# A change to a kernel

A Trainium2 kernel in raw Bass. Each change is traced through the code before it is run; then its result is given, and at the end why.

## The inputs

From the reference program:

~~~python
kernel_name = 'mk_flamingo_gated_d1_seqx_r4_5d6da5'
~~~

The reference program's inputs, by name, type and shape:

~~~text
x: float32 [4, 1024, 256]
ctx_1024: float32 [4, 154, 256]
g_xattn: float32 [1]
g_ffn: float32 [1]
L0_xattn_Wk: float32 [256, 256]
L0_xattn_Wv: float32 [256, 256]
L0_xattn_Wq: float32 [256, 256]
L0_xattn_Wo: float32 [256, 256]
L0_xattn_p_params: float32 [16, 9]
L0_ffn_gate_w: float32 [8, 256]
L0_ffn_correction_bias: float32 [8]
L0_ffn_Wg: float32 [8, 256, 128]
L0_ffn_Wu: float32 [8, 256, 128]
L0_ffn_Wd: float32 [8, 128, 256]
L0_ffn_Wg_s: float32 [256, 128]
L0_ffn_Wu_s: float32 [256, 128]
L0_ffn_Wd_s: float32 [128, 256]
~~~

## The kernel

This version passes the check below. Parts that the changes do not touch are left out, as marked.

~~~python
from contextlib import ExitStack
import concourse.bass as bass
import numpy as np
from concourse import mybir
F32 = mybir.dt.float32
F32R = mybir.dt.float32r
ALU = mybir.AluOpType
ACT = mybir.ActivationFunctionType
AX_X = mybir.AxisListType.X
# ... lines 10 to 19 stand in the diff
HALF = 512
NSTK = H // 2
PAIR = 2 * KL
SW = PAIR + 2 * DIST
# ... lines 24 to 26 left out
NEG = -1e30
# ... lines 28 to 64 left out
def attention(nc, outer, ctx, x1, tg, t):
    def sb(name, shape, dt=F32, where=ctx):
        return where.enter_context(nc.sbuf_tensor(name, shape, dt))
    def sem(name):
        return outer.enter_context(nc.semaphore(name))
    TU = NT // 2
    gates = sb("gates", [P, 2], where=outer)
    wo = sb("wo", [P, 2, D], where=outer)
    va = sb("va", [P, H, 32], where=outer)
    vb = sb("vb", [P, NG, 4, 32], where=outer)
    ex = sb("ex", [P, 2, 5, HALF], where=outer)
# ... lines 76 to 84 left out
    def con(name, p0=0, p1=P):
        lo, hi = CONST[name]
        return cst[p0:p1, lo:hi]
# ... lines 88 to 91 left out
    idr, cmask = sb("idr", [P, P], F32R), sb("cmask", [P, P], F32R)
    ctxb = sb("ctxb", [P, C, KPAD])
    stats, mv = sb("stats", [P, TU, 6]), sb("mv", [P, TU, 2])
    veps, rstd = sb("veps", [P, TU]), sb("rstd", [P, TU])
    km = sb("km", [96, NSTK, SW], F32R)
    ks = sb("ks", [P, NSTK, PAIR], F32R)
# ... lines 98 to 108 stand in the diff
    raws = (raw_first, raw)
    wq = raw[:, 0, :].rearrange("p (c d) -> p c d", c=C)
    den_d = nc.dram_tensor("den_d", (4, NG * HALF), F32).ap()
    rden_d = nc.dram_tensor("rden_d", (4, NG * HALF), F32).ap()
    W = [ctx.enter_context(nc.psum_tensor(f"work{i}", [P, HALF], F32)) for i in range(2)]
    SM = ctx.enter_context(nc.psum_tensor("smax", [P, 3, HALF], F32))
    STP = ctx.enter_context(nc.psum_tensor("sT", [P, 2, HALF], F32))
    ST = [STP[:, i, :] for i in range(2)]
    MAX_BANKS = [SM[:, i, :] for i in range(3)]
    M_START = MAX_BANKS + ST
    OT = ctx.enter_context(nc.psum_tensor("oT", [P, HALF], F32))
    x_in, w_in, c_in = [sem(f"x_in{i}") for i in range(B)], sem("w_in"), sem("ctx_in")
    wk_in, kv_in, x_first = sem("wk_in"), sem("wv_wo_in"), sem("x_first_half_in")
    const_set, pool_set, wq_set, rel_set = sem("const_set"), sem("pool_set"), sem("wq_set"), sem("rel_set")
    rel_step = sem("rel_step")
    waited = sem("waited")
    g_set = sem("g_set")
    stat_s, mv_s, veps_s, rstd_s, xn_s = sem("stat"), sem("mv"), sem("veps"), sem("rstd"), sem("xn")
    xT_ps, xT_hi, work_free = sem("xT_ps"), sem("xT_hi"), sem("work_free")
    k_ps, kp_s, kh_s, kl_s, v_ps = sem("k_ps"), sem("kp"), sem("k_hi"), sem("k_lo"), sem("v_ps")
    kh_first = sem("k_hi_first_batch")
# ... lines 130 to 138 stand in the diff
    at_s, y_ps = sem("at"), sem("y_ps")
    NI = 20
    NW0, NWORK = 13, 18
    FIRST_USE, K_USE, X_USE, V_USE, Q_USE, M_USE, Y_USE = (0, 11), 0, (3, 11), 5, (6, 13), (8, 15), (9, 16)
# ... lines 143 to 171 stand in the diff
    def batches(eng, unit):
# ... lines 173 to 184 left out
    def sync(sp, load_weights):
        for dst, src in ((cst[:], t["cst"][:, 0:NKEPT]), (raw[:, 1, 0:2 * P], t["cst"][:, NKEPT:NKEPT + 2 * P])):
            sp.dma_start(dst, src).then_inc(w_in, 16)
        sp.dma_start(x1[:, 0:TU, :], t["x"][0][:, 0:TU, :]).then_inc(x_first, 16)
        for dst, src in ((raw[:, 0, :], t["wq"].rearrange("p c d -> p (c d)")), (rel[:], t["rel"]), (gates[:], t["gates"])):
# ... lines 190 to 198 left out
        def q_stack(h, part):
            n = slice(h * HALF, (h + 1) * HALF)
            for r, src in enumerate((qh, ql, qh)):
                for i in (2 * part, 2 * part + 1):
                    sp.dma_start(qs[32 * r:32 * r + 32, i::4, n].bitcast(F32),
                                 src[32 * i:32 * i + 32, :, :].bitcast(F32)).then_inc(qs_in[h][part], 16)
# ... lines 205 to 215 stand in the diff
            sp.dma_start(den_d.rearrange("j (g n) -> j g n", g=NG), kept[HD::32, :, :]).then_inc(den_out, 16)
# ... lines 217 to 228 left out
        def unit(b, h, carry, ahead):
# ... lines 230 to 241 left out
            if h == 1 and ahead:
                sp.wait_ge(kl_s, 2 * (b + 2))
                sp.nop().then_inc(waited, 1)
# ... lines 245 to 254 stand in the diff
                sp.wait_ge(st_ps, NI * u + 15)
# ... lines 256 to 264 left out
        for part in range(2):
            q_stack(0, part)
        sp.wait_ge(v_ps, 1)
        sp.wait_ge(kl_s, 2)
# ... lines 269 to 275 stand in the diff
        batches(sp, unit)
        divisors(2 * B - 1, 1)
# ... lines 278 to 285 stand in the diff
            nc.gpsimd.tensor_tensor(veps[:], mv[:, :, 1], con("eps"), ALU.add).then_inc(veps_s, 1)
            pool.wait_ge(veps_s, u + 1)
            nc.gpsimd.tensor_tensor(rstd[:], veps[:], con("mhalf"), ALU.pow).then_inc(rstd_s, 1)
        def divide(u, h):
            pool.wait_ge(rden_in, 128 * (u + 1))
            pool.wait_ge(shift_in, 64 * (u + 1))
            pool.nop().then_inc(waited, 1)
            for g in range(2):
                nc.gpsimd.tensor_tensor(at[:, g, :], raws[h][:, g, :], at[:, g, :], ALU.mult).then_inc(at_s, 1)
        def short_chunk(b):
# ... lines 296 to 302 stand in the diff
            pool.wait_ge(work_free, use + 1)
            pool.nop().then_inc(waited, 1)
            nc.gpsimd.tensor_copy(va[:, :, 0:HD], vs[:, 0:D].rearrange("p (h d) -> p h d", h=H)).then_inc(v_s, 1)
            strip = con("strip").unsqueeze(1).unsqueeze(3).broadcast_to([P, NG, 4, HD])
# ... lines 307 to 350 stand in the diff
                rstd_of(u + 2)
# ... lines 352 to 361 stand in the diff
        rstd_of(1)
        short_chunk(0)
        values(7)
        near(0, True)
        batches(pool, unit)
        return lambda: divide(2 * B - 1, 1)
    def scalar(act):
# ... lines 369 to 372 left out
        def constants_late():
            nc.scalar.copy(cmask[:], raw[:, 1, P:2 * P]).then_inc(const_set, 1)
            act.wait_ge(rel_set, 3)
            for r, src in enumerate((relh, relh, rell)):
                nc.scalar.copy(km[32 * r:32 * r + 32, :, PAIR:SW],
# ... lines 378 to 384 stand in the diff
                               con("head", 96, 128).rearrange("p (s j) -> p s j", j=2)[:, par::2, :].unsqueeze(3)
                               .broadcast_to([32, NG, 2, K1])).then_inc(const_set, 1)
            nc.scalar.copy(ks[96:128, :, :].rearrange("p s (j k) -> p s j k", j=2),
                           con("head", 96, 128).rearrange("p (s j) -> p s j", j=2).unsqueeze(3)
                           .broadcast_to([32, NSTK, 2, KL])).then_inc(const_set, 1)
        def x_hi(u, use, chunks=range(C)):
            for c in chunks:
                act.wait_ge(xT_ps, 2 * u + c + 1)
                nc.scalar.copy(xth[:, c, :], W[(use + c) % 2][:]).then_inc(xT_hi, 1)
# ... lines 394 to 405 stand in the diff
            for j in range(2):
                nc.scalar.mul(km[:, stk, j * KL:(j + 1) * KL], kp[:, stk, :], con("odd", 0, 96)[:, j:j + 1])\
                    .then_inc(kh_first, 1)
        def q_out(u, use, chunks=range(C)):
# ... lines 410 to 421 stand in the diff
                act.wait_ge(at_s, 2 * (u - 1))
            nc.scalar.copy(raws[h][:, g, :], OT[:]).then_inc(raw_s, 1)
        def unit(b, h, carry, ahead):
# ... lines 425 to 435 stand in the diff
                    x_hi(u + 2, NW0 + X_USE[h], (i - 6,))
                if i == 11 and ahead:
                    for part in range(2):
# ... lines 439 to 450 stand in the diff
                    k_hi(b + 1, (i - 14,))
# ... lines 452 to 454 left out
        constants_late()
# ... lines 456 to 471 stand in the diff
        last_one.then_inc(pool_set, 1)
        def tile_stats(b, h, tiles=range(TU)):
            for i in tiles:
                nc.vector.bn_stats(stats[:, i, :], x1[:, b * NT + TU * h + i, :]).then_inc(stat_s, 1)
# ... lines 476 to 489 left out
        def x_lo(u, use, chunks=range(C)):
# ... lines 491 to 494 left out
        def q_lo(u, use, chunks=range(C)):
            for c in chunks:
                dve.wait_ge(q_hi, 2 * u + c + 1)
                nc.vector.tensor_tensor(ql[:, c, :], W[(use + c) % 2][:], qh[:, c, :], ALU.subtract)\
                    .then_inc(work_free, 1)
# ... lines 500 to 512 left out
        def k_lo_first(part):
            stk = slice(K_PARTS[part].start, K_PARTS[part].stop)
# ... lines 515 to 517 left out
                done = nc.vector.scalar_tensor_tensor(lo, kp[64:96, stk, :], con("odd", 64, 96)[:, j:j + 1], lo,
                                                      ALU.mult, ALU.subtract)
                if part == 2:
                    done.then_inc(kl_s, 1)
        def k_lo(b, heads):
            for j in heads:
                lo = km[64:96, :, j * KL:(j + 1) * KL]
                dve.wait_ge(kh_s, 2 * (b - 1) + j + 1)
                nc.vector.scalar_tensor_tensor(lo, kp[64:96, :, :], con("odd", 64, 96)[:, j:j + 1], lo,
                                               ALU.mult, ALU.subtract).then_inc(kl_s, 1)
# ... lines 528 to 575 stand in the diff
                .then_inc(nmh_s, 1)
            dve.wait_ge(nmh_s, 2 * b + h + 1)
            nc.vector.scalar_tensor_tensor(nm[:, r, H:2 * H], mx[:, r, :], -1.0, nm[:, r, 0:H],
# ... lines 579 to 589 stand in the diff
            dve.wait_ge(den_in, 16 * (u + 1))
            nc.vector.reciprocal(dent[:], dent[:]).then_inc(rden_s, 1)
        def residual(b, h, pr, use):
            dve.wait_ge(y_ps, 2 * (2 * b + h) + pr + 1)
            tile = b * NT + TU * h + 2 * pr
            xs = x1[:, bass.ds(tile, 2), :]
            nc.vector.scalar_tensor_tensor(xs, W[use % 2][:].rearrange("p (t d) -> p t d", t=2), tg[:, 0:1], xs,
                                           ALU.mult, ALU.add).then_inc(work_free, 1)
        def unused(n, b, use):
            dve.wait_ge(work_free, NW0 + NWORK * b + use)
            dve.sem_inc(work_free, n)
# ... lines 601 to 610 stand in the diff
                if i == 2 and ahead:
                    norm_stats(b + 1, h)
                if i in K_READ and ahead and h == 0:
                    part = K_READ.index(i)
                    k_in(b + 1, NW0 + K_USE + part, part)
                if i == 4 and ahead:
# ... lines 617 to 644 stand in the diff
                    if carry:
# ... lines 646 to 657 left out
        for j in range(2):
            nc.vector.tensor_scalar(relm[:, j, :], reld[:], con("odd")[:, j:j + 1], None, ALU.mult)
            last_one = nc.vector.tensor_scalar(relh[:, j, :], reld[:], con("odd")[:, j:j + 1], None, ALU.mult)
# ... lines 661 to 674 left out
        v_in(0, 7, True)
# ... lines 676 to 693 stand in the diff
        batches(dve, unit)
        def last_residual():
            for pr in range(2):
                residual(B - 1, 1, pr, NW0 + pr)
        return lambda: reciprocals(2 * B - 1), last_residual
    def tensor(pe):
        pe.wait_ge(w_in, 5 * 16)
        pe.wait_ge(wq_set, 2)
        ident = idr[:].bitcast(F32)
# ... lines 703 to 706 left out
        START = NWORK - NW0
        def transposes(u, b, use, chunks=range(C)):
            for c in chunks:
# ... lines 710 to 713 left out
                for j in range(TU):
                    last_one = nc.tensor.transpose(w[:, j * P:(j + 1) * P], xn[:, j, c * P:(c + 1) * P], ident)
                last_one.then_inc(xT_ps, 1)
        def keys(b, use_b, use, stacks=range(NSTK)):
            for s in stacks:
# ... lines 719 to 722 left out
                for c in range(C):
                    last_one = nc.tensor.matmul(W[(NW0 + use + part) % 2][0:96, k * KL:(k + 1) * KL], wk[:, c, s, :],
# ... lines 725 to 727 left out
        def values_in(b, use_b, use, parts=range(5)):
            for part in parts:
# ... lines 730 to 732 left out
                w = W[(NW0 + use) % 2]
                j = part - 1
                for c in range(C):
# ... lines 736 to 742 stand in the diff
                    last_one.then_inc(v_ps, 1)
        def queries(use_b, x_use, use, pieces=range(4)):
            for m, c in (divmod(piece, C) for piece in pieces):
                if c == 0:
                    pe.wait_ge(work_free, NW0 + NWORK * use_b + x_use + 2)
                    pe.wait_ge(work_free, NW0 + NWORK * use_b + use + m - 1)
                w = W[(NW0 + use + m) % 2]
                for k, (wa, xa) in enumerate(((wql, xth), (wqh, xtl), (wqh, xth))):
                    last_one = nc.tensor.matmul(w[:], wa[:, c, m * P:(m + 1) * P], xa[:, c, :],
                                                start=(c == 0 and k == 0), stop=(c == C - 1 and k == 2))
# ... lines 753 to 784 stand in the diff
            u = 2 * b + h
            g, i = divmod(step, 5)
            if not (start and step < 2):
                pe.wait_ge(exp_s, NI * u + step - 1)
# ... lines 789 to 820 stand in the diff
            pe.wait_ge(exp_s, NI * u + 5 * g + 4 + short)
            if not short:
                if not (start and g == 0):
                    pe.wait_ge(raw_s, NG * u + g)
# ... lines 825 to 834 stand in the diff
        def project(b, h, pr, use_b, use):
            pe.wait_ge(at_s, 2 * (2 * b + h + 1))
            w = work(use_b, use)
            for k in range(2):
                j = 2 * pr + k
                for g in range(2):
                    last_one = nc.tensor.matmul(w[:, k * D:(k + 1) * D], at[:, g, j * P:(j + 1) * P], wo[:, g, :],
                                                start=(g == 0), stop=(g == 1))
            last_one.then_inc(y_ps, 1)
        def unit(b, h, carry, ahead):
            u = 2 * b + h
            start = h == 0 and not carry
            for i in range(NI):
# ... lines 848 to 860 left out
                if i in (8, 9) and ahead and h == 0:
# ... lines 862 to 871 stand in the diff
        pe.wait_ge(wk_in, 16)
        keys(0, -1, START + 4)
# ... lines 874 to 895 stand in the diff
            values(B - 1, 1, NG - 1, short)
        def finish():
            for pr in range(2):
# ... lines 899 to 901 left out
def experts(nc, ctx, x1, tg, t, out, attend):
    (attend_sync, attend_gpsimd, attend_scalar, attend_vector, attend_tensor, scores_done, exp_done, raw_done,
     residual_done) = attend
    def sb(name, shape, dt=F32):
        return ctx.enter_context(nc.sbuf_tensor(name, shape, dt))
    def sem(name):
        return ctx.enter_context(nc.semaphore(name))
# ... lines 909 to 911 left out
    XW = 2 * C * I + D
    wx = sb("wx", [P, NE1, XW])
    cst = sb("cst2", [P, NCONST])
    def con(name, p0=0, p1=P):
        lo, hi = CONST[name]
        return cst[p0:p1, lo:hi]
# ... lines 918 to 926 left out
    rows = sb("rows", [32 + E, HALF])
# ... lines 928 to 940 left out
    R = 3
    sg = sb("sg", [P, R, HALF])
    hh, hl = sb("hh", [P, R, HALF], F32R), sb("hl", [P, R, HALF], F32R)
    def bank(name):
        return ctx.enter_context(nc.psum_tensor(name, [P, HALF], F32))
    PY = [bank("py0"), bank("py1")]
    PG = [bank("pg0"), bank("pg1")]
    PM = bank("pm")
# ... lines 949 to 958 left out
    waited = sem("waited_b")
# ... lines 960 to 1219 left out
        ident = con("ident")
# ... lines 1221 to 1352 left out
~~~

## The check

Each version is built for the chip and then run in the instruction-level simulator with its race detector on. The run must end, and the outputs must be finite and agree with the reference within bounds. A version can fail by a data race, a semaphore race, a deadlock, NaN or inf, wrong values, a read of memory that it has not written, or a refusal by the build. The simulator fills memory that was never written with NaN and refuses most reads of bytes that still belong to an earlier tile.

## Change 1, to the kernel above

~~~diff
--- before.py
+++ after.py
@@ -10,10 +10,12 @@
 P = 128
 B, S, D = 4, 1024, 256
 KL = 154
-K1 = KL - P
 KPAD = 160
 H, HD = 16, 16
 DIST = 4
+KM = P - DIST
+K1 = KL - KM
+ND = 7
 E, I = 8, 128
 NT = S // P
 C = D // P
@@ -98,11 +100,13 @@
     k2 = sb("k2", [P, NSTK, P], F32R)
     qs = sb("qs", [P, NSTK, S], F32R)
     vs = sb("vs", [P, D + 64])
-    sx = sb("sx", [P, 2, NSTK, SW])
-    relc, rotc, relr = sb("relc", [P, H, DIST]), sb("rotc", [P, H, 4, DIST]), sb("relr", [P, H, 4])
-    d0, d1 = sb("d0", [P, H, P]), sb("d1", [P, H, 32])
-    kp = d0[0:96, :, :].rearrange("p h k -> p (h k)")[:, 0:NSTK * KL].rearrange("p (s k) -> p s k", s=NSTK)
-    tp = sb("tp", [P, H, 32])
+    kp = sb("kp", [96, NSTK, KL])
+    relc, rotc = sb("relc", [P, 2 * H, DIST]), sb("rotc", [P, 2 * H, 4, DIST])
+    relr = sb("relr", [P, 2 * H, 4])
+    relr_h, relr_l = sb("relr_h", [P, 2 * H, 4], F32R), sb("relr_l", [P, 2 * H, 4], F32R)
+    d0 = [sb(f"d0{part}", [P, H, P], F32R) for part in ("h", "l")]
+    d0s = [sb(f"d0s{part}", [P, H, 32], F32R) for part in ("h", "l")]
+    d1 = [sb(f"d1{part}", [P, H, 32], F32R) for part in ("h", "l")]
     mx, nm = sb("mx", [P, NT, H]), sb("nm", [P, NT, 2 * H])
     mt = sb("mt", [2 * H, HALF], F32R)
     raw_first = sb("raw_first", [P, NG, HALF])
@@ -130,9 +134,8 @@
     q_ps, q_hi = sem("q_ps"), sem("q_hi")
     ks_in, k2_s, v_s = [sem(f"ks_in{g}") for g in range(NG)], sem("k2"), sem("v")
     qs_in, ms_in = [[sem(f"qs_in{h}{part}") for part in range(2)] for h in range(2)], sem("ms_in")
-    sm_ps, sx_s, mx_s = sem("scores_ps"), sem("sx"), sem("mx")
-    relc_s, d_s, sadd_s, sub_s = sem("relc"), sem("d"), sem("sadd"), sem("sub")
-    sub0_s = sem("sub0")
+    sm_ps, mx_s = sem("scores_ps"), sem("mx")
+    relc_s, d_s = sem("relc"), sem("d")
     nmh_s, nm_s, mT_ps, mT_s = sem("nm_hi"), sem("nm"), sem("mT_ps"), sem("mT")
     st_ps, exp_s, pv_ps, raw_s = sem("sT_ps"), sem("exp"), sem("pv_ps"), sem("raw")
     shift_in, den_out, den_in, rden_s, rden_out, rden_in = sem("shift_in"), sem("den_out"), sem("den_in"), sem("rden"), sem("rden_out"), sem("rden_in")
@@ -143,29 +146,28 @@
     K_PARTS = (range(0, 3), range(3, 6), range(6, 8))
     K_READ = (3, 4, 5)
     NM = TU * NSTK // 2
-    NEAR = NM
-    ORDER = ((0, 0), (0, 1), (2, 0), (2, 1), (1, 0), (1, 1), (0, 2), (0, 3),
-             (1, 2), (1, 3), (2, 2), (2, 3), (3, 0), (3, 1), (3, 2), (3, 3))
-    SECOND = 6
-    SEEK = ((2, 1, 2, 1, 2, 2, 1, 1, 1, 2, 1), (1, 1, 1, 1, 1, 2, 1, 1, 1, 2, 2, 1, 1))
+    PASS = (((2, 0), (2, 1), (3, 0), None, (3, 1), (2, 2), (2, 3), (3, 2), (3, 3),
+             (1, 0), (1, 1), (1, 2), (1, 3), (0, 0), (0, 1), (0, 2), (0, 3)),
+            ((0, 0), (0, 1), (1, 0), (1, 1), (2, 0), (2, 1), (0, 2), (0, 3),
+             (1, 2), (1, 3), (2, 2), (2, 3), (3, 0), (3, 1), (3, 2), (3, 3)))
+    REL = PASS[0].index(None)
+    SECOND = (REL, 6)
+    SEEK = ((1, 1, 1, 1, 2, 2, 1, 0, 1, 1, 1, 1, 0, 1, 1, 2), (1, 1, 1, 1, 1, 2, 1, 1, 1, 2, 2, 1, 1))
+    M_STEP = (15, 17)
     RING = 3
-    PER_MAX = 3 * NM
-    TILE0, TILE1 = (7, 8, 9, 9), (11, 12, 13)
+    PER_MAX, PER_PASS = 4 * NM, 4 * NM + 2
     def sought(h, step):
         return range(sum(SEEK[h][:step]), sum(SEEK[h][:step + 1]))
     def m_tile(h, p):
-        return TU * h + ORDER[p][0]
-    def m_stacks(p):
-        s = 2 * (0, 2, 1, 3)[ORDER[p][1]]
-        return slice(s, s + 2)
-    def is_near(h, q):
-        return h == 0 and ORDER[q // 2][0] < 2
-    def copied(q):
-        return sum(is_near(0, i) for i in range(q))
+        return TU * h + PASS[h][p][0]
+    def m_stack_of(h, q):
+        return 2 * (0, 2, 1, 3)[PASS[h][q // 2][1]] + q % 2
+    def is_rel(h, q):
+        return PASS[h][q // 2] is None
     def reduced(h, q):
-        return sum(not is_near(h, i) for i in range(q))
-    def near_copied(tile):
-        return copied(2 * max(p for p in range(NM) if ORDER[p][0] == tile) + 2)
+        return sum(not is_rel(h, i) for i in range(q))
+    def first_of(tile):
+        return min(p for p in range(len(PASS[0])) if PASS[0][p] is not None and PASS[0][p][0] == tile)
     def body(unit, b, first=False, last=False):
         unit(b, 0, not first, not last)
         unit(b, 1, True, not last)
@@ -205,11 +207,6 @@
         def k_stack(g):
             sp.dma_start(ks[0:96, 2 * g:2 * g + 2, :].bitcast(F32), km[:, 2 * g:2 * g + 2, 0:PAIR].bitcast(F32))\
                 .then_inc(ks_in[g], 16)
-        def m_stack(b, h):
-            q0 = HALF // 2 if h == 0 else 0
-            sp.wait_ge(mT_s, 2 * b + h + 1)
-            sp.dma_start(qs[96:128, :, h * HALF + q0:(h + 1) * HALF].bitcast(F32),
-                         mt[:, q0:HALF].unsqueeze(1).broadcast_to([32, NSTK, HALF - q0]).bitcast(F32)).then_inc(ms_in, 16)
         def divisors(u, h):
             kept = raws[h]
             sp.wait_ge(raw_s, NG * (u + 1))
@@ -245,10 +242,6 @@
                 for g in range(2):
                     sp.wait_ge(st_ps, NI * u + 5 * (g + 1))
                     k_stack(g)
-            if h == 0:
-                m_stack(b, 1)
-            elif ahead:
-                m_stack(b + 1, 0)
             if ahead:
                 sp.wait_ge(work_free, NW0 + NWORK * b + Q_USE[h] + 2)
                 sp.nop().then_inc(waited, 1)
@@ -269,7 +262,6 @@
         for g in range(NG):
             k_stack(g)
         sp.dma_start(ctxb[:], t["ctx"][1]).then_inc(c_in, 16)
-        m_stack(0, 0)
         sp.wait_ge(work_free, 12)
         for part in range(2):
             q_stack(1, part)
@@ -278,8 +270,9 @@
     def gpsimd(pool):
         nc.gpsimd.memset(va[:], 0.0).then_inc(pool_set, 1)
         nc.gpsimd.memset(vb[:], 0.0).then_inc(pool_set, 1)
-        nc.gpsimd.memset(tp[:], 0.0).then_inc(pool_set, 1)
         nc.gpsimd.memset(k2[:].bitcast(F32), 0.0).then_inc(pool_set, 1)
+        for part, rest in zip(d0s, (NEG, 0.0)):
+            nc.gpsimd.memset(part[:].bitcast(F32), rest).then_inc(pool_set, 1)
         pool.wait_ge(w_in, 5 * 16)
         def rstd_of(u):
             pool.wait_ge(mv_s, TU * (u + 1))
@@ -296,7 +289,7 @@
             pool.wait_ge(kl_s, 2 * (b + 1))
             pool.nop().then_inc(waited, 1)
             for par in range(2):
-                src = km[:, par::2, 0:PAIR].rearrange("p s (j k) -> p s j k", j=2)[:, :, :, P:KL]
+                src = km[:, par::2, 0:PAIR].rearrange("p s (j k) -> p s j k", j=2)[:, :, :, KM:KL]
                 dst = k2[0:96, par::2, :].rearrange("p s (q k) -> p s q k", q=4)[:, :, 2 * par:2 * par + 2, 0:K1]
                 nc.gpsimd.tensor_copy(dst, src).then_inc(k2_s, 1)
         def values(use):
@@ -307,44 +300,43 @@
             nc.gpsimd.tensor_tensor(vb[:, :, :, 0:HD], strip,
                                     vs[:, D:D + 64].rearrange("p (g d) -> p g d", g=NG).unsqueeze(2)
                                     .broadcast_to([P, NG, 4, HD]), ALU.mult).then_inc(v_s, 1)
-        def near(b, start, between=None):
-            for i, (dt, band, width) in enumerate(((d0, "band0", P), (d1, "band1", 32))):
-                n = 6 * b + 3 * i
-                pool.wait_ge(sx_s, NEAR * b + near_copied(i))
-                if i == 0 and not start:
-                    pool.wait_ge(sadd_s, 7 * b)
-                if not (i == 0 and start):
-                    pool.wait_ge(d_s, 4 * b + 2 * i)
-                pool.nop().then_inc(waited, 1)
-                src = sx[:, i, :, PAIR:SW].rearrange("p s (j d) -> p s j d", j=2)
-                nc.gpsimd.tensor_copy(relc[:].rearrange("p (s j) d -> p s j d", j=2), src).then_inc(relc_s, 1)
-                pool.wait_ge(relc_s, 2 * b + i + 1)
-                rot = con("rot").rearrange("p (r d) -> p r d", r=4).unsqueeze(1).broadcast_to([P, H, 4, DIST])
-                nc.gpsimd.tensor_tensor(rotc[:], relc[:].unsqueeze(2).broadcast_to([P, H, 4, DIST]), rot,
-                                        ALU.mult).then_inc(rel_step, 1)
-                pool.wait_ge(rel_step, n + 1)
-                nc.gpsimd.tensor_tensor(rotc[:, :, :, 0:2], rotc[:, :, :, 0:2], rotc[:, :, :, 2:4],
-                                        ALU.add).then_inc(rel_step, 1)
-                pool.wait_ge(rel_step, n + 2)
-                nc.gpsimd.tensor_tensor(relr[:], rotc[:, :, :, 0], rotc[:, :, :, 1], ALU.add).then_inc(rel_step, 1)
-                pool.wait_ge(rel_step, n + 3)
-                for half in (slice(0, H // 2), slice(H // 2, H)) if i == 0 else (slice(0, H),):
-                    heads = half.stop - half.start
-                    nc.gpsimd.tensor_tensor(
-                        dt[:, half, :].rearrange("p h (a r) -> p h a r", r=4),
-                        relr[:, half, :].unsqueeze(2).broadcast_to([P, heads, width // 4, 4]),
-                        con(band).rearrange("p (a r) -> p a r", r=4).unsqueeze(1)
-                        .broadcast_to([P, heads, width // 4, 4]), ALU.mult).then_inc(d_s, 1)
-            pool.wait_ge(d_s, 4 * b + 3)
-            nc.gpsimd.tensor_tensor(d1[:], d1[:], con("causal1").unsqueeze(1).broadcast_to([P, H, 32]),
+        def near(b, start):
+            n = 5 * b
+            pool.wait_ge(relc_s, 2 * (b + 1))
+            if not start:
+                pool.wait_ge(st_ps, NI * (2 * b - 1))
+            pool.nop().then_inc(waited, 1)
+            shape = [P, 2 * H, 4, DIST]
+            rot = con("rot").rearrange("p (r d) -> p r d", r=4).unsqueeze(1).broadcast_to(shape)
+            nc.gpsimd.tensor_tensor(rotc[:], relc[:].unsqueeze(2).broadcast_to(shape), rot, ALU.mult).then_inc(rel_step, 1)
+            pool.wait_ge(rel_step, n + 1)
+            nc.gpsimd.tensor_tensor(rotc[:, :, :, 0:2], rotc[:, :, :, 0:2], rotc[:, :, :, 2:4], ALU.add).then_inc(rel_step, 1)
+            pool.wait_ge(rel_step, n + 2)
+            nc.gpsimd.tensor_tensor(relr[:], rotc[:, :, :, 0], rotc[:, :, :, 1], ALU.add).then_inc(rel_step, 1)
+            pool.wait_ge(rel_step, n + 3)
+            nc.gpsimd.tensor_copy(relr_h[:], relr[:]).then_inc(rel_step, 1)
+            pool.wait_ge(rel_step, n + 4)
+            nc.gpsimd.tensor_tensor(relr_l[:], relr[:], relr_h[:], ALU.subtract).then_inc(rel_step, 1)
+            pool.wait_ge(rel_step, n + 5)
+            def banded(out, part, tile, band, width):
+                nc.gpsimd.tensor_tensor(
+                    out.rearrange("p h (a r) -> p h a r", r=4),
+                    part[:, tile * H:(tile + 1) * H, :].unsqueeze(2).broadcast_to([P, H, width // 4, 4]),
+                    con(band).rearrange("p (a r) -> p a r", r=4).unsqueeze(1).broadcast_to([P, H, width // 4, 4]),
+                    ALU.mult).then_inc(d_s, 1)
+            banded(d1[0][:], relr_h, 1, "band1", 32)
+            pool.wait_ge(d_s, ND * b + 1)
+            nc.gpsimd.tensor_tensor(d1[0][:], d1[0][:], con("causal1").unsqueeze(1).broadcast_to([P, H, 32]),
                                     ALU.add).then_inc(d_s, 1)
-            keys = sx[:, 0, :, 0:PAIR].rearrange("p s (j k) -> p s j k", j=2)[:, :, :, 0:P]
-            largest = mx[:, 0, :].rearrange("p (s j) -> p s j", j=2).unsqueeze(3).broadcast_to([P, NSTK, 2, P])
-            for i, half in enumerate((slice(0, NSTK // 2), slice(NSTK // 2, NSTK))):
-                pool.wait_ge(sadd_s, 7 * b + 3 + i)
-                nc.gpsimd.tensor_tensor(keys[:, half], keys[:, half], largest[:, half], ALU.subtract).then_inc(sub0_s, 1)
-            if between is not None:
-                divide(between, 0)
+            banded(d1[1][:], relr_l, 1, "band1", 32)
+            banded(d0[0][:], relr_h, 0, "band0", P)
+            banded(d0[1][:], relr_l, 0, "band0", P)
+            pool.wait_ge(d_s, ND * b + 4)
+            nc.gpsimd.tensor_tensor(d0s[0][:, :, 0:DIST], d0[0][:, :, KM:P],
+                                    cmask[:, KM:P].bitcast(F32).unsqueeze(1).broadcast_to([P, H, DIST]),
+                                    ALU.add).then_inc(d_s, 1)
+            pool.wait_ge(d_s, ND * b + 5)
+            nc.gpsimd.tensor_copy(d0s[1][:, :, 0:DIST], d0[1][:, :, KM:P]).then_inc(d_s, 1)
         def unit(b, h, carry, ahead):
             u = 2 * b + h
             if ahead:
@@ -352,10 +344,11 @@
             if carry and h == 0:
                 pool.wait_ge(pv_ps, NG * u)
                 values(NW0 + NWORK * (b - 1) + V_USE)
-            if carry and not (h == 1 and ahead):
+            if h == 1 and ahead:
+                near(b + 1, False)
+            if carry:
                 divide(u - 1, 1 - h)
             if h == 1 and ahead:
-                near(b + 1, False, u - 1)
                 pool.wait_ge(st_ps, NI * (u + 1))
                 short_chunk(b + 1)
         rstd_of(0)
@@ -378,7 +371,7 @@
                                src[0:32, :, :].rearrange("p j d -> p (j d)").unsqueeze(1)
                                .broadcast_to([32, NSTK, 2 * DIST])).then_inc(const_set, 1)
         def selectors():
-            act.wait_ge(pool_set, 4)
+            act.wait_ge(pool_set, 3)
             for par in range(2):
                 nc.scalar.copy(k2[96:128, par::2, :].rearrange("p s (q k) -> p s q k", q=4)
                                [:, :, 2 * par:2 * par + 2, 0:K1],
@@ -394,12 +387,12 @@
         def k_hi(b, heads):
             if 0 in heads:
                 act.wait_ge(kp_s, 3 * (b + 1))
-                act.wait_ge(sm_ps, 4 * NM * b)
+                act.wait_ge(sm_ps, PER_PASS * b)
                 act.wait_ge(k2_s, 2 * b)
                 for g in range(NG):
                     act.wait_ge(ks_in[g], 16 * b)
             for j in heads:
-                nc.scalar.mul(km[:, :, j * KL:(j + 1) * KL], kp, con("odd", 0, 96)[:, j:j + 1]).then_inc(kh_s, 1)
+                nc.scalar.mul(km[:, :, j * KL:(j + 1) * KL], kp[:], con("odd", 0, 96)[:, j:j + 1]).then_inc(kh_s, 1)
         def k_hi_first(part):
             stk = slice(K_PARTS[part].start, K_PARTS[part].stop)
             act.wait_ge(kp_s, part + 1)
@@ -410,12 +403,18 @@
             for c in chunks:
                 act.wait_ge(q_ps, 2 * u + c + 1)
                 nc.scalar.copy(qh[:, c, :], W[(use + c) % 2][:]).then_inc(q_hi, 1)
-        def near(b, p, banks=MAX_BANKS):
-            for k in range(2):
-                q = 2 * p + k
-                act.wait_ge(sm_ps, 4 * NM * b + q + 1)
-                nc.scalar.copy(sx[:, m_tile(0, p), m_stacks(p).start + k, :], banks[q % len(banks)][:, 0:SW])\
-                    .then_inc(sx_s, 1)
+        def rel_out(b, banks=MAX_BANKS):
+            if not (isinstance(b, int) and b == 0):
+                act.wait_ge(d_s, ND * b)
+            for tile in range(2):
+                q = 2 * REL + tile
+                act.wait_ge(sm_ps, PER_PASS * b + q + 1)
+                nc.scalar.copy(relc[:, tile * H:(tile + 1) * H, :].rearrange("p h d -> p (h d)"),
+                               banks[q % len(banks)][:, 0:H * DIST]).then_inc(relc_s, 1)
+        def m_stack(b, h):
+            act.wait_ge(mT_s, 2 * b + h + 1)
+            act.dma_start(qs[96:128, :, h * HALF:(h + 1) * HALF].bitcast(F32),
+                          mt[:].unsqueeze(1).broadcast_to([32, NSTK, HALF]).bitcast(F32)).then_inc(ms_in, 16)
         def raw_out(u, h, g):
             act.wait_ge(pv_ps, NG * u + g + 1)
             if not (isinstance(u, int) and u < 2):
@@ -425,11 +424,13 @@
             u = 2 * b + h
             for i in range(NI):
                 g = i // 5
-                q0 = P if h == 0 and i % 5 == 4 else 0
+                rows = KM if i % 5 < 4 else P
+                q0 = KM if h == 0 and i % 5 == 4 else 0
                 if i % 5 == 0 and not (h == 0 and not carry and g < 2):
                     act.wait_ge(pv_ps, NG * u + g - 1)
                 act.wait_ge(st_ps, NI * u + i + 1)
-                nc.scalar.activation(ex[:, g % 2, i % 5, q0:HALF], ST[i % 2][:, q0:HALF], ACT.Exp).then_inc(exp_s, 1)
+                nc.scalar.activation(ex[0:rows, g % 2, i % 5, q0:HALF], ST[i % 2][0:rows, q0:HALF], ACT.Exp)\
+                    .then_inc(exp_s, 1)
                 if i == 4 and carry:
                     raw_out(u - 1, 1 - h, 3)
                 if i in (6, 7) and ahead:
@@ -439,12 +440,10 @@
                         act.wait_ge(qs_in[1 - h][part], 16 * 6 * (b + h + 1))
                 if i in (11, 13) and ahead:
                     q_out(u + 2, NW0 + Q_USE[h], ((i - 11) // 2,))
-                if ahead and h == 1:
-                    if i == 0:
-                        act.wait_ge(sub_s, 3 * (b + 1))
-                    for p in sought(0, i):
-                        if m_tile(0, p) < 2:
-                            near(b + 1, p)
+                if ahead and h == 1 and REL in sought(0, i):
+                    rel_out(b + 1)
+                if i == M_STEP[h] and (h == 0 or ahead):
+                    m_stack(b + h, 1 - h)
                 if i in (9, 14, 19):
                     raw_out(u, h, i // 5 - 1)
                 if ahead and h == 0 and i in (14, 15):
@@ -456,16 +455,15 @@
         for part in range(3):
             k_hi_first(part)
         x_hi(1, 8)
-        for p in range(NM):
-            if m_tile(0, p) < 2:
-                near(0, p, M_START)
+        rel_out(0, M_START)
         for part in range(2):
             act.wait_ge(qs_in[0][part], 16 * 6)
         q_out(1, 10)
+        m_stack(0, 0)
         batches(act, unit)
         raw_out(2 * B - 1, 1, 3)
     def vector(dve):
-        dve.wait_ge(pool_set, 4)
+        dve.wait_ge(pool_set, 2)
         nc.vector.memset(va[:, :, HD:HD + 1], 1.0)
         for j in range(4):
             last_one = nc.vector.memset(vb[32 * j:32 * j + K1, :, j, HD:HD + 1], 1.0)
@@ -528,48 +526,15 @@
         def maximum(b, h, p, banks=MAX_BANKS):
             for k in range(2):
                 q = 2 * p + k
-                stk = m_stacks(p).start + k
-                dve.wait_ge(sm_ps, 2 * NM * (2 * b + h) + q + 1)
+                stk = m_stack_of(h, q)
+                keys = P if h == 0 and m_tile(h, p) == 0 else KL
+                dve.wait_ge(sm_ps, PER_PASS * b + 2 * len(PASS[0]) * h + q + 1)
                 nc.vector.reduce_max(mx[:, m_tile(h, p), 2 * stk:2 * stk + 2],
-                                     banks[q % len(banks)][:, 0:PAIR].rearrange("p (j k) -> p j k", j=2), AX_X)\
-                    .then_inc(mx_s, 1)
-        def by_stack(ap):
-            return ap.rearrange("p (s j) k -> p s j k", j=2)
-        def over(ap, n):
-            return ap.rearrange("p (s j) -> p s j", j=2).unsqueeze(3).broadcast_to([P, NSTK, 2, n])
-        HALVES = (slice(0, NSTK // 2), slice(NSTK // 2, NSTK))
-        def tile0(b, part):
-            half = HALVES[part % 2]
-            keys = sx[:, 0, half, 0:PAIR].rearrange("p s (j k) -> p s j k", j=2)[:, :, :, 0:P]
-            if part < 2:
-                dve.wait_ge(d_s, 4 * b + part + 1)
-                nc.vector.tensor_tensor(keys, keys, by_stack(d0[:])[:, half], ALU.add).then_inc(sadd_s, 1)
-            else:
-                dve.wait_ge(sadd_s, 7 * b + part - 1)
-                nc.vector.reduce_max(mx[:, 0, 2 * half.start:2 * half.stop].rearrange("p (s j) -> p s j", j=2), keys,
-                                     AX_X).then_inc(sadd_s, 1)
-        def tile1(b, part):
-            keys = sx[:, 1, :, 0:PAIR].rearrange("p s (j k) -> p s j k", j=2)
-            if part == 0:
-                dve.wait_ge(d_s, 4 * b + 4)
-                nc.vector.tensor_tensor(keys[:, :, :, P - DIST:KL], keys[:, :, :, P - DIST:KL],
-                                        by_stack(d1[:, :, 0:K1 + DIST]), ALU.add).then_inc(sadd_s, 1)
-            elif part < 3:
-                half = HALVES[part - 1]
-                dve.wait_ge(sadd_s, 7 * b + 5)
-                nc.vector.reduce_max(mx[:, 1, 2 * half.start:2 * half.stop].rearrange("p (s j) -> p s j", j=2),
-                                     keys[:, half], AX_X).then_inc(sadd_s, 1)
-            else:
-                dve.wait_ge(sadd_s, 7 * b + 7)
-                for half in HALVES:
-                    nc.vector.tensor_tensor(keys[:, half, :, 0:P], keys[:, half, :, 0:P],
-                                            over(mx[:, 1, :], P)[:, half], ALU.subtract).then_inc(sub_s, 1)
-                    if half.start == 0:
-                        nc.vector.tensor_tensor(by_stack(tp[:, :, 0:K1]), keys[:, :, :, P:KL], over(mx[:, 1, :], K1),
-                                                ALU.subtract).then_inc(sub_s, 1)
+                                     banks[q % len(banks)][:, 0:PAIR].rearrange("p (j k) -> p j k", j=2)[:, :, 0:keys],
+                                     AX_X).then_inc(mx_s, 1)
         def minus_max(b, h, start=False):
-            r = slice(2 if h == 0 else TU, TU * (h + 1))
-            dve.wait_ge(mx_s, PER_MAX * b + (NM if h == 0 else PER_MAX))
+            r = slice(TU * h, TU * (h + 1))
+            dve.wait_ge(mx_s, PER_MAX * b + 2 * NM * (h + 1))
             if not start:
                 dve.wait_ge(mT_ps, 2 * b + h)
             nc.vector.scalar_tensor_tensor(nm[:, r, 0:H].bitcast(F32R), mx[:, r, :], -2.0, mx[:, r, :], ALU.mult, ALU.add)\
@@ -579,11 +544,10 @@
                                            ALU.mult, ALU.subtract).then_inc(nm_s, 1)
         def max_out(b, h, use, start=False):
             u = 2 * b + h
-            q0 = HALF // 2 if h == 0 else 0
             dve.wait_ge(mT_ps, u + 1)
             if not start:
                 dve.wait_ge(ms_in, 16 * u)
-            nc.vector.tensor_copy(mt[:, q0:HALF], W[use % 2][0:32, q0:HALF]).then_inc(mT_s, 1)
+            nc.vector.tensor_copy(mt[:], W[use % 2][0:32, :]).then_inc(mT_s, 1)
             dve.wait_ge(mT_s, u + 1)
             nc.vector.nop().then_inc(work_free, 1)
         def reciprocals(u):
@@ -601,10 +565,9 @@
         def unit(b, h, carry, ahead):
             u = 2 * b + h
             mb, mh = b + h, 1 - h
-            diagonal = h == 1 and ahead
             for i in range(NI):
                 for p in sought(mh, i):
-                    if h == 0 or ahead and m_tile(mh, p) >= 2:
+                    if h == 0 or ahead and p != REL:
                         maximum(mb, mh, p)
                 if i in (0, 1) and ahead:
                     tile_stats(b + 1, h, (2 * i, 2 * i + 1))
@@ -617,28 +580,21 @@
                     normalised(b + 1, h)
                 if i in (7, 8) and ahead:
                     x_lo(u + 2, NW0 + X_USE[h], (i - 7,))
-                for part in range(4):
-                    if diagonal and i == TILE0[part]:
-                        tile0(b + 1, part)
                 if i == 10 and ahead and h == 0:
                     v_in(b + 1, NW0 + V_USE, False)
-                if i == 10 and carry:
+                if i == 8 and carry:
                     reciprocals(u - 1)
-                if diagonal and i in TILE1:
-                    tile1(b + 1, TILE1.index(i))
-                if i == 13 and (h == 0 or ahead):
-                    minus_max(mb, mh)
                 if i in (12, 14) and ahead:
                     q_lo(u + 2, NW0 + Q_USE[h], ((i - 12) // 2,))
                 if i == 12 and not ahead:
                     unused(M_USE[h] - FIRST_USE[h], b, FIRST_USE[h])
-                if i == 15:
+                if i == M_STEP[h] - 1 and (h == 0 or ahead):
+                    minus_max(mb, mh)
+                if i == M_STEP[h]:
                     if h == 0 or ahead:
                         max_out(mb, mh, NW0 + M_USE[h])
                     else:
                         unused(1, b, M_USE[h])
-                    if diagonal:
-                        tile1(b + 1, 3)
                 if h == 0 and ahead and i in (15, 16):
                     k_lo(b + 1, (i - 15,))
                 if i in (18, 19):
@@ -676,18 +632,13 @@
         k_lo_first(1)
         k_lo_first(2)
         x_lo(1, 8)
-        for p in range(NM):
-            if m_tile(0, p) >= 2:
+        for p in range(len(PASS[0])):
+            if p != REL:
                 maximum(0, 0, p, M_START)
-        q_lo(1, 10)
-        for part in range(2):
-            tile0(0, part)
+            if p == first_of(1) - 1:
+                q_lo(1, 10)
         minus_max(0, 0, start=True)
         max_out(0, 0, 12, start=True)
-        for part in range(2, 4):
-            tile0(0, part)
-        for part in range(4):
-            tile1(0, part)
         for i in range(1, B):
             dve.wait_ge(x_in[i], 16)
         dve.wait_ge(g_set, 1)
@@ -736,7 +687,7 @@
                     if part == 0:
                         nc.tensor.matmul(w[:, 0:D], ctxb[:, c, 0:P], wv[:, c, :], start=(c == 0), stop=(c == C - 1))
                     else:
-                        last_one = nc.tensor.matmul(w[32 * j:32 * j + 32, D:D + 64], ctxb[:, c, P:KPAD],
+                        last_one = nc.tensor.matmul(w[32 * j:32 * j + 32, D:D + 64], ctxb[:, c, KM:KM + 32],
                                                     wv[:, c, :].rearrange("p (g j d) -> p g j d", g=NG, j=4)[:, :, j, :],
                                                     start=(c == 0), stop=(c == C - 1))
                 if part == 4:
@@ -753,32 +704,53 @@
                 if c == C - 1:
                     last_one.then_inc(q_ps, 1)
         def max_scores(b, h, p, k):
-            if p in (0, SECOND) and k == 0:
-                pe.wait_ge(qs_in[h][p // SECOND], 16 * 6 * (b + 1))
+            if p in (0, SECOND[h]) and k == 0:
+                pe.wait_ge(qs_in[h][int(p > 0)], 16 * 6 * (b + 1))
             if h == 0 and p == 0 and k == 0:
                 pe.wait_ge(kl_s, 2 * (b + 1))
             q = 2 * p + k
             if q == 0:
-                pe.wait_ge(mx_s, PER_MAX * b + NM * h)
-            elif q >= RING and is_near(h, q - RING):
-                pe.wait_ge(sx_s, NEAR * b + copied(q - RING + 1))
+                pe.wait_ge(mx_s, PER_MAX * b + 2 * NM * h)
+            elif q >= RING and is_rel(h, q - RING):
+                pe.wait_ge(relc_s, 2 * b + q - RING - 2 * REL + 1)
             elif q >= RING:
-                pe.wait_ge(mx_s, PER_MAX * b + NM * h + reduced(h, q - RING + 1))
-            stack_scores(m_tile(h, p), p, k, MAX_BANKS[q % RING])
-        def stack_scores(tile, p, k, bank):
-            width = SW if tile < 2 else PAIR
-            s = m_stacks(p).start + k
-            last_one = nc.tensor.matmul(bank[:, 0:width], qs[0:96, s, tile * P:(tile + 1) * P], km[:, s, 0:width],
+                pe.wait_ge(mx_s, PER_MAX * b + 2 * NM * h + reduced(h, q - RING + 1))
+            if h == 0 and k == 0:
+                near_ready(b, p)
+            stack_scores(b, h, q, MAX_BANKS[q % RING])
+        def near_ready(b, p):
+            if p == first_of(1):
+                pe.wait_ge(d_s, ND * b + 3)
+            if p == first_of(0):
+                pe.wait_ge(d_s, ND * (b + 1))
+        def stack_scores(b, h, q, bank):
+            if is_rel(h, q):
+                tile = q % 2
+                for s in range(NSTK):
+                    last_one = nc.tensor.matmul(bank[:, 2 * DIST * s:2 * DIST * (s + 1)],
+                                                qs[0:96, s, tile * P:(tile + 1) * P], km[:, s, PAIR:SW],
+                                                start=True, stop=True)
+                last_one.then_inc(sm_ps, 1)
+                return
+            s = m_stack_of(h, q)
+            tile = m_tile(h, q // 2)
+            last_one = nc.tensor.matmul(bank[:, 0:PAIR], qs[0:96, s, tile * P:(tile + 1) * P], km[:, s, 0:PAIR],
                                         start=True, stop=True)
+            both = bank[:, 0:PAIR].rearrange("p (j k) -> p j k", j=2)
             if tile == 0:
-                last_one = nc.tensor.matmul(bank[:, 0:PAIR].rearrange("p (j k) -> p j k", j=2)[:, :, 0:P], idr[:],
-                                            cmask[:].unsqueeze(1).broadcast_to([P, 2, P]), start=False, stop=True,
-                                            skip_group_check=True)
+                for add in (cmask[:, 0:P].unsqueeze(1).broadcast_to([P, 2, P]), d0[0][:, 2 * s:2 * s + 2, :],
+                            d0[1][:, 2 * s:2 * s + 2, :]):
+                    last_one = nc.tensor.matmul(both[:, :, 0:P], idr[:], add, start=False, stop=True,
+                                                skip_group_check=True)
+            elif tile == 1:
+                for part in d1:
+                    last_one = nc.tensor.matmul(both[:, :, KM:KL], idr[:], part[:, 2 * s:2 * s + 2, 0:K1],
+                                                start=False, stop=True, skip_group_check=True)
             last_one.then_inc(sm_ps, 1)
         def max_T(b, h, use_b, use):
             w = work(use_b, use)
             pe.wait_ge(nm_s, 2 * b + h + 1)
-            for j in range(2 - 2 * h, TU):
+            for j in range(TU):
                 last_one = nc.tensor.transpose(w[0:32, j * P:(j + 1) * P], nm[:, TU * h + j, :], ident)
             last_one.then_inc(mT_ps, 1)
         def score(b, h, step, start):
@@ -789,32 +761,32 @@
             if step == 0:
                 pe.wait_ge(ms_in, 16 * (u + 1))
             if h == 0:
-                if step == 0:
-                    pe.wait_ge(sub0_s, 2 * b + 1)
-                    pe.wait_ge(sub_s, 3 * b + 2)
-                if step == 2 * 5:
-                    pe.wait_ge(sub0_s, 2 * (b + 1))
-                    pe.wait_ge(sub_s, 3 * (b + 1))
                 if i == 0:
                     pe.wait_ge(ks_in[g], 16 * (b + 1))
                 if step == 4:
                     pe.wait_ge(k2_s, 2 * (b + 1))
             out = ST[step % 2]
-            q0 = HALF // 2 if h == 0 else 0
-            q = slice(h * HALF + q0, (h + 1) * HALF)
+            def add(q, keys, corrections):
+                for part in corrections:
+                    last = nc.tensor.matmul(out[0:keys, q], part, idr[:, q.start % P:(q.stop - 1) % P + 1], start=False,
+                                            stop=True, skip_group_check=True)
+                return last
             if i < 4:
                 s, j = divmod(4 * g + i, 2)
+                last_one = nc.tensor.matmul(out[0:KM, :], ks[:, s, j * KL:j * KL + KM],
+                                            qs[:, s, h * HALF:(h + 1) * HALF], start=True, stop=True)
                 if h == 0:
-                    for k in range(2):
-                        nc.tensor.transpose(out[:, k * P:(k + 1) * P], sx[:, k, s, j * KL:j * KL + P], ident)
-                last_one = nc.tensor.matmul(out[:, q0:HALF], ks[:, s, j * KL:j * KL + P], qs[:, s, q], start=True,
-                                            stop=True)
+                    last_one = add(slice(0, P), KM, [cmask[:, 0:KM]] + [part[:, 4 * g + i, 0:KM] for part in d0])
             else:
+                q0 = KM if h == 0 else 0
+                for k in range(2):
+                    last_one = nc.tensor.matmul(out[:, q0:HALF], k2[:, 2 * g + k, :],
+                                                qs[:, 2 * g + k, h * HALF + q0:(h + 1) * HALF],
+                                                start=(k == 0), stop=(k == 1))
                 if h == 0:
-                    nc.tensor.transpose(out[:, P:2 * P], tp[:, 4 * g:4 * g + 4, :].rearrange("p h k -> p (h k)"), ident)
-                for k in range(2):
-                    last_one = nc.tensor.matmul(out[:, q0:HALF], k2[:, 2 * g + k, :], qs[:, 2 * g + k, q],
-                                                start=(k == 0), stop=(k == 1))
+                    heads = slice(4 * g, 4 * g + 4)
+                    add(slice(KM, P), P, [part[:, heads, :] for part in d0s])
+                    last_one = add(slice(P, 2 * P), P, [part[:, heads, :] for part in d1])
             last_one.then_inc(st_ps, 1)
         def values(b, h, g, short, start=False):
             u = 2 * b + h
@@ -825,10 +797,10 @@
                 if h == 0 and g == 0:
                     pe.wait_ge(v_s, 2 * (b + 1))
                 for j in range(4):
-                    nc.tensor.matmul(OT[32 * j:32 * j + 32, :], va[:, 4 * g + j, :], ex[:, g % 2, j, :],
+                    nc.tensor.matmul(OT[32 * j:32 * j + 32, :], va[0:KM, 4 * g + j, :], ex[0:KM, g % 2, j, :],
                                      start=True, stop=True)
             else:
-                q0 = P if h == 0 else 0
+                q0 = KM if h == 0 else 0
                 nc.tensor.matmul(OT[:, q0:HALF], vb[:, g, :, :].rearrange("p j d -> p (j d)"),
                                  ex[:, g % 2, 4, q0:HALF], start=False, stop=True, skip_group_check=True)\
                     .then_inc(pv_ps, 1)
@@ -862,10 +834,10 @@
                     values_in(b + 1, b, V_USE, ((0, 1), (2, 3, 4))[i - 8])
                 if i in (9, 10, 11, 12) and ahead:
                     queries(b, X_USE[h], Q_USE[h], (i - 9,))
-                if i == 15 and (h == 0 or ahead):
+                if i == M_STEP[h] and (h == 0 or ahead):
                     max_T(b + h, 1 - h, b, M_USE[h])
-                if carry and i in ((19,) if h == 1 and not ahead else (17, 19)):
-                    for pr in (range(2) if h == 1 and not ahead else ((i - 17) // 2,)):
+                if carry and i in ((19,) if h == 1 and not ahead else (18, 19)):
+                    for pr in (range(2) if h == 1 and not ahead else (i - 18,)):
                         project(b - 1 + h, 1 - h, pr, b, Y_USE[h] + pr)
         transposes(0, -1, START)
         queries(-1, START, START + 2)
@@ -874,22 +846,24 @@
         pe.wait_ge(kv_in, 2 * 16)
         values_in(0, -1, START + 7)
         transposes(1, -1, START + 8)
-        pe.wait_ge(pool_set, 5)
+        pe.wait_ge(pool_set, 6)
         pe.wait_ge(const_set, 8)
-        for p in range(NM):
-            if p in (0, SECOND):
-                pe.wait_ge(qs_in[0][p // SECOND], 16 * 6)
+        for p in range(len(PASS[0])):
+            if p in (0, SECOND[0]):
+                pe.wait_ge(qs_in[0][int(p > 0)], 16 * 6)
             if p == 0:
                 pe.wait_ge(kl_s, 2)
+            near_ready(0, p)
+            if p == first_of(1):
+                queries(-1, START + 8, START + 10)
             for k in range(2):
                 q = 2 * p + k
                 last = q - len(M_START)
-                if last >= 0 and is_near(0, last):
-                    pe.wait_ge(sx_s, copied(last + 1))
+                if last >= 0 and is_rel(0, last):
+                    pe.wait_ge(relc_s, last - 2 * REL + 1)
                 elif last >= 0:
                     pe.wait_ge(mx_s, reduced(0, last + 1))
-                stack_scores(m_tile(0, p), p, k, M_START[q % len(M_START)])
-        queries(-1, START + 8, START + 10)
+                stack_scores(0, 0, q, M_START[q % len(M_START)])
         max_T(0, 0, -1, START + 12)
         batches(pe, unit)
         for short in range(2):
~~~

### Trace

**Step 1. Hunks in order.**
- Constants: K1 becomes KL-KM = 30, with KM = 124 and ND = 7.
- Buffers: sx and tp go; kp stands alone; relc, rotc and relr double; relr_h, relr_l, d0[2], d0s[2] and d1[2] are F32R.
- Semaphores: sx_s, sadd_s, sub_s and sub0_s go.
- Schedule: PASS, REL, SECOND, SEEK, M_STEP, PER_PASS.
- sync: m_stack leaves for the scalar queue.
- gpsimd: the tp memset goes and two d0s memsets follow k2; `near` is rewritten; `divide` moves.
- scalar: `pool_set` wait 4 becomes 3; `rel_out` replaces `near`; ex uses fewer rows.
- vector: `pool_set` wait 4 becomes 2; tile0 and tile1 go; minus_max and max_out cover four tiles.
- tensor: corrections enter PSUM as identity matmuls; `pool_set` wait 5 becomes 6; the value split moves to KM.

**Step 2. Space.** Removed per partition: sx 20224, d0 8192, d1 2048, tp 2048, relc 256, rotc 1024, relr 256, in all 34048 bytes. Added: kp 4928, relc 512, rotc 2048, three relr buffers 1536, d0 16384, d0s 4096, d1 4096, in all 33600. The use shrinks by 448 bytes.

**Step 3. Pass counts.** SEEK[0] sums to 17 and SEEK[1] to 16, matching the PASS lengths. Scores post 34 + 32 = 66 = `4 * NM + 2`. Maxima post 32 per half, 64 per batch. The first three h=0 entries use stacks 0, 1, 4 and 5, which part 0 of q_stack fills (`i::4` with i = 0, 1). REL at p = 3 reads all stacks, and SECOND[0] = 3 waits for part 1. Ring trip q = 9 overwrites the bank of q = 6, the first REL result, after `relc_s` 2b + 1; q = 10 waits for 2b + 2. The ring holds.

**Step 4. The PSUM corrections.** Does `start=False` always land on set bits? For i < 4 the first matmul writes out[0:124, 0:512] with start, and the additions hit rows 0:124, columns 0:128. For i = 4 columns 124:512 are started, then d0s is added to 124:128 and d1 to 128:256. The slice `idr[:, q.start % P:(q.stop - 1) % P + 1]` gives 0:128, 124:128 and 0:128. In the maximum pass PAIR columns are started, and 0:128 or 124:154 of each head is added. By the Trainium skill's PSUM page, a matmul without the first flag adds where the bit is set, so these accumulate. The eight REL matmuls share a bank, but each is a complete product on its own eight columns; clearing bits does not clear data.

**Step 5. Key split.** k2 takes KM:KL, 30 keys. Values use `ctxb[:, c, KM:KM + 32]`, columns 124 to 155 of 160. The ones in vb cover 30 rows per head. Queries below 124 cannot see keys from 124 on, so q0 = KM is consistent. d0s starts at NEG, and its first four keys receive d0 plus cmask, which leaves keys from 128 on masked for tile 0. ex rows 124:128 of long chunks are neither written nor read, because both operands of the value matmul use 0:KM.

**Step 6. near.** `rel_step` posts 5 per call and n = 5b. `d_s` posts: d1h 1, causal 2, d1l 3, d0h 4, d0l 5, d0s 6 and 7, so ND = 7. The tile 1 gate at p = 9 waits for 7b + 3; the tile 0 gate at p = 13 waits for 7(b + 1). Rewriting d0 for b + 1 waits for `st_ps` NI(2b + 1), the end of the h = 0 scores of batch b. relc is overwritten after `d_s` ND*b. cmask reaches Pool through PE's const_set wait, then sm_ps, then relc_s. This closes.

**Step 7. Moved m_stack and order of units.** In the h = 1 unit the last sought step is 15, minus_max is at 16, and max_T, max_out and m_stack are at 17. For h = 0 they come at 14 and 15, with the last maximum at 12. ACT waits for mT_s only after its exp of that step, so PE can reach max_T. At the start, PE issues p = 0 to 8, then waits for `d_s` 3; Pool gets there from rel_out(0), which ACT runs before q_out(1). No cycle appears.

**Step 8. pool_set, increment by increment.** New Pool order:
`memset(va[:], 0.0).then_inc(pool_set, 1)`,
`memset(vb[:], 0.0)...`,
`memset(k2[:].bitcast(F32), 0.0)...`,
then two d0s memsets. The vector engine adds one more: `dve.wait_ge(pool_set, 2)`, one small va memset, four small vb memsets, `last_one.then_inc(pool_set, 1)`. The total is 6, so PE's wait for 6 requires all of them.

Which increments can satisfy ACT's `act.wait_ge(pool_set, 3)` in selectors? Its purpose is the k2 memset, since selectors writes k2[96:128]. After va and vb the value is 2, and that alone releases the vector engine. From then on the k2 memset on Pool and `last_one` on the vector engine are unordered. The Trainium skill's overview says that engines run in parallel and synchronize only through semaphores. The value 3 can therefore be {va, vb, k2} or {va, vb, last_one}.

Is the second case plausible in time? k2 holds 8 × 128 = 1024 words per partition; the vector memsets write 16 elements, then four per partition in each of four instructions. The vector increment can well come first. In that case selectors may write rows 96:128 of k2 while the zero memset still runs, and zeros can replace the selector.

Did the old counts have this choice? There k2 was the fourth increment and the vector engine waited for 4, so its increment was always the fifth. ACT's wait for 4 meant exactly the four Pool memsets. Lowering the vector wait to 2 removed that order.

**Step 9. Can another line close it?** Printed selectors lines contain only that wait before the k2 write. The call of selectors and a few scalar lines are left out, so a late call might make the bytes safe in time. Lateness in time alone would not make the threshold 3 name one set of increments, since nothing printed makes `last_one` wait for the k2 memset.

**Step 10. Weighing.** Arithmetic, bounds, space and waiting order hold in the printed code. The fault is the shared count: two engines post to pool_set with no order between them around an intermediate threshold. It arises at startup, before attention scores, and does not need the bad schedule to occur in order to be detected as ambiguous. An actual overlap of the k2 memset and selectors ranks second, as it depends on timing and on unprinted placement. The forecast is a semaphore race on `pool_set`.

Verdict before the run: it fails with a semaphore race (chance of passing: 14 in 100).

### Result

The version failed with a semaphore race.

~~~text
SemaphoreRace: Activation (I-946) waits for semaphore $110 pool_set >= 3, which can be met by Pool (I-529) (incremented it to 1), Pool (I-530) (incremented it to 2), Pool (I-531) (incremented it to 3) and also by Pool (I-529) (incremented it to 1), Pool (I-530) (incremented it to 2), DVE (I-1933) (incremented it to 6): on hardware the wait may pass after either.
~~~

## Trying a fix

Step 8 found this fault: I-531 is the `k2` memset, I-1933 is `last_one`, and I-946 is the wait in `selectors`. The vector wait for 2 frees I-1933 too early. Waiting for 3 orders it after every increment that Activation counts.

~~~diff
--- before.py
+++ after.py
@@ -464,5 +464,5 @@
         raw_out(2 * B - 1, 1, 3)
     def vector(dve):
-        dve.wait_ge(pool_set, 2)
+        dve.wait_ge(pool_set, 3)
         nc.vector.memset(va[:, :, HD:HD + 1], 1.0)
         for j in range(4):
~~~

Pool posts its first three increments without waiting, so the new threshold cannot block. `last_one` then follows all three, Activation's 3 names one set, and the tensor engine's 6 still needs all six. It also orders the `k2` memset before vector work that Pool's `short_chunk` later waits for. No space or count changes. The main risk is a second fault hidden by this one, in the large rewrite or in left-out lines. Chance of passing: 77 in 100.

The patched version passed the check.

The run confirms that DVE's wait for 3 ends the semaphore race, and the check reached no second fault; the patched version was not run on a chip. The patch cures the fault: `last_one` now follows the three posts that ACT counts. It gives up the overlap of DVE's small va and vb memsets with Pool's k2 memset. The two d0s memsets stay outside that wait, and nothing else of the change is undone.

## Why change 1 failed

The message names two sets of increments that can meet ACT's wait for 3. The deciding rule is that an increment that a wait did not count, and that can take the place of one that it counted, is safe only when it is ordered after the wait or after the increments that the wait counted. In the changed code `last_one`, released at 2, is ordered after neither. Before the change, k2 was Pool's fourth post and both DVE and ACT waited for 4. DVE's post was thus always the fifth.

On a chip the wait may pass early, as the message says. Whether zeros then overwrite `k2[96:128]` depends on where `selectors` is called, which is not printed (not run).

The trace in hindsight. The forecast was right. Step 8 decided it: it counted six posts, found that two release DVE, and explained why the old 4/4 pairing was safe. The space sums (34048, 33600, 448), the pass counts (17, 16, 66) and the `d_s` numbering recount correctly.

One loose statement: step 5 says "d0s starts at NEG", but `zip(d0s, (NEG, 0.0))` gives NEG only to `d0s[0]`; `d0s[1]` starts at 0.0. Its masking conclusion still holds.

Step 5 also leans on unprinted contents of the mask constants. Step 9 correctly leaves the call of `selectors` open. The failing run settles the ambiguous wait, not whether k2 would actually be overwritten. The patched version passed with only DVE's threshold raised, so the rest of the change passes this check as printed.

To carry over. When a change adds posts to a semaphore shared by two engines, or lowers one poster's own wait, list for every intermediate threshold each set of increments that can reach it. A threshold equal to the total number of posts leaves only one set; so does ordering the other engine's post after all the posts that the threshold is meant to count, or after the wait itself.
